# Linear-attention block with multi-scale depthwise convolution and top-two routed feed-forward

A Trainium2 kernel in raw Bass, and a series of changes to it. Each change is traced through the code, then its result is given.

The kernel pipelines eight images through steps. In step s it normalises and projects image s, runs convolution and attention parts of images s-1 and s-2, and runs the routed feed-forward of image s-3. For each kind of step, `schedule` builds one list of items, and the tensor, scalar and pool engines walk that list in order, while the vector engine runs the depthwise taps and a few small tasks at fixed positions. Most matrix results pass through the two PSUM banks `wbk[0]` and `wbk[1]`: `bank_filled` tells the scalar engine that a bank is ready, and `bank_drained` tells the tensor engine that it is free again. Wait values come from the lists themselves: `FIL` gives an item's fill number, `NF` the fills of a step, and `taps_done` and `base_done` the tap counts. Some taps are taken off the vector engine as `base` items, which the scalar engine scales (`tap_scaled`) and the pool adds into `dwo` (`tap_added`).

## The inputs

The reference program's inputs, by name, type and shape:

~~~text
x: float32 [8, 256, 32, 32]
L0_conv_qkv_w: float32 [768, 256, 1, 1]
L0_conv_agg_dw_w: float32 [768, 1, 5, 5]
L0_conv_agg_pw_w: float32 [768, 8, 1, 1]
L0_conv_proj_w: float32 [256, 512, 1, 1]
L0_conv_bn_gamma: float32 [256]
L0_conv_bn_beta: float32 [256]
L0_conv_bn_mean: float32 [256]
L0_conv_bn_var: float32 [256]
L0_ffn_router_w: float32 [11, 256]
L0_ffn_W1: float32 [6, 256, 341]
L0_ffn_b1: float32 [6, 341]
L0_ffn_W2: float32 [6, 341, 256]
L0_ffn_b2: float32 [6, 256]
~~~

## The kernel

This version passes the check below. Parts that the changes do not touch are left out, as marked.

~~~python
import numpy as np
from contextlib import ExitStack
import concourse.bass as bass
from concourse import mybir
F32 = mybir.dt.float32
F16 = mybir.dt.float16
U32 = mybir.dt.uint32
ALU = mybir.AluOpType
ACT = mybir.ActivationFunctionType
AX_X = mybir.AxisListType.X
P = 128
B, C, HH, WW = 8, 256, 32, 32
T = HH * WW
CT = C // P
QKV = 3 * C
QT = QKV // P
DIM = 8
TAPS = 5
E, F = 6, 341
FT = (E * F + P - 1) // P
NP_ = 11
CH = 512
NCH = T // CH
TT = T // P
HG = P // DIM
RD = P + HG
WB = 2
GB = 4
LAG = 3
X_SCALE, W_SCALE, G_SCALE = 256.0, 64.0, 16.0
LN_C_EPS, LN_T_EPS, ATT_EPS, BN_EPS = 1e-6, 1e-5, 1e-15, 1e-5
CENTER = (TAPS // 2) * TAPS + TAPS // 2
LAST_TAP = CENTER + 1
BASE_TAPS = [CENTER + TAPS, CENTER - TAPS, CENTER - 1, CENTER + 2 * TAPS, CENTER - 2 * TAPS, CENTER - 2]
def base_taps(first, m):
    return (0 if m < 2 else len(BASE_TAPS)) if first else 3
def tap_order(first, pair):
    skip = BASE_TAPS[:base_taps(first, 2 * pair)] + [CENTER, LAST_TAP]
    return [CENTER] + [t for t in range(TAPS * TAPS) if t not in skip] + [LAST_TAP, None]
def tap_ops(first, pair):
    return sum(2 * len(tap_order(first, p)) for p in range(pair))
def schedule(a, d, c, f):
    o = []
    features = list(range(NCH * FT)) if f else []
    todo = list(features)
    def second(k):
        n = features[k]
        o.append(("second", n))
        if n % FT == FT - 1:
            o.append(("final", n // FT))
    def ffn(k):
        for _ in range(k):
            if todo:
                k = len(features) - len(todo)
                n = todo.pop(0)
                o.append(("ffn", n))
                if k > 0:
                    o.append(("gsplit", n - 1))
                if k >= LAG:
                    second(k - LAG)
    def with_base(items):
        for item in items:
            o.append(item)
            o.extend(waiting[:at_a_time])
            del waiting[:at_a_time]
    def qkv(m):
        with_base(("qkv", m, ch) for ch in range(NCH))
    def agg(*ms):
        o.extend(("agg", m, ch) for m in ms for ch in range(NCH))
    first = d and not c
    waiting = [("base", 1, m, i) for m in range(2, QT) for i in range(base_taps(first, m))] if d else []
    at_a_time = 6 if first else 1
    def spread_out(items, every):
        for n, item in enumerate(items):
            o.append(item)
            if n % every == every - 1:
                ffn(1)
# ... lines 78 to 116 left out
    if d:
        spread_out([("tok", t) for t in range(2, TT)], 1)
        with_base([("kv", 0, 0), ("kv", 0, 1)])
        o.append(("mask", 0))
    if c:
        o.extend([("stats", 1, 0), ("rnorm", 1)])
    ffn(1)
    if d:
        spread_out([("att", 0, t) for t in range(TT)], 1)
        o.append(("scale", 0))
    if c:
        o.extend([("rbc", 1, ch) for ch in range(NCH)] + [("apply", 1)])
    ffn(2)
    if d:
        o.extend(("back", 0, ch, g) for ch in range(NCH) for g in range(2))
    if c:
        o.extend([("high", 1), ("low", 1)])
    ffn(1)
    if c:
        o.append(("usum",))
    if a:
        qkv(0)
        qkv(1)
    if c:
        o.append(("logits",))
    ffn(1)
    o.extend(waiting)
    if d:
        agg(0, 1)
    waiting = [("base", 0, m, i) for m in range(2) for i in range(base_taps(not d, m))] if a else []
    ffn(2)
    if a:
        qkv(2)
    if d:
        with_base(("agg", m, ch) for m in (2, 3) for ch in range(NCH))
    o.extend(waiting)
    if c and not a:
        o.append(("exp",))
    ffn(len(todo))
    if f:
        o.append(("gsplit", features[-1]))
        second(len(features) - LAG)
    for ch in range(NCH):
        if a:
            o.append(("qkv", 3, ch))
        if f:
            second(len(features) - LAG + 1 + ch)
    if c and a:
        o.append(("exp",))
    return o
BANKED = ("qkv", "agg", "kv", "stats", "rbc", "att", "back", "proj", "tok", "logits", "ffn")
def fills(order):
    return {it: n for n, it in enumerate([it for it in order if it[0] in BANKED])}
def past(s, k):
    return not isinstance(s, int) or s >= k
def build(nc, x, w_qkv, w_dw, w_pw, w_proj, bn, bn_rows, w_router, w1, b1, w2, b2, parts, out):
    with ExitStack() as ctx:
        def sb(name, shape, dt=F32):
            return ctx.enter_context(nc.sbuf_tensor(name, shape, dt))
        def sem(name):
            return ctx.enter_context(nc.semaphore(name))
# ... lines 178 to 234 left out
        dacc = ctx.enter_context(nc.psum_tensor("dacc", [P, 2, T], F32))
        acc = ctx.enter_context(nc.psum_tensor("acc", [P, CT, CH], F32))
        wbk = [ctx.enter_context(nc.psum_tensor(f"wbk{i}", [P, CH], F32)) for i in range(WB)]
# ... lines 238 to 288 left out
        SEED = 4
        NB = CT * NCH
        ROUTE = 13
        block = ctx.enter_context(nc.Block())
        KINDS = [(1, 0, 0, 0), (1, 1, 0, 0), (1, 1, 1, 0), (1, 1, 1, 1), (0, 1, 1, 1), (0, 0, 1, 1), (0, 0, 0, 1)]
        FULL = KINDS[3]
        ORD = {k: schedule(*k) for k in KINDS}
        FIL = {k: fills(o) for k, o in ORD.items()}
        NF = {k: len(f) for k, f in FIL.items()}
        assert all(n % WB == 0 for n in NF.values()) and B % 2 == 0
        def tail(kind, s, it):
            before = FULL if kind == FULL and past(s, 4) else KINDS[KINDS.index(kind) - 1]
            return NF[before] - (FIL[before][it] + 1)
        def is_first(j):
            return isinstance(j, int) and j == 0
        def taps_done(j, pair):
            if is_first(j):
                return tap_ops(True, pair)
            return j * tap_ops(False, QT // 2) + (tap_ops(True, QT // 2) - tap_ops(False, QT // 2)
                                                  + tap_ops(False, pair))
        def base_done(j, m):
            def before(first, m):
                return sum(base_taps(first, i) for i in range(m))
            if is_first(j):
                return before(True, m)
            return j * before(False, QT) + (before(True, QT) - before(False, QT) + before(False, m))
        def drained_qkv(kind, s, base, d, m):
            if d == 1 and m < 4:
                return base - tail(kind, s, ("qkv", m, NCH - 1))
            return base + (FIL[kind]["qkv", m, NCH - 1] + 1)
        def clip(tap):
            dy, dx = tap // TAPS - TAPS // 2, tap % TAPS - TAPS // 2
            oy, iy, ny = max(0, -dy), max(0, dy), HH - abs(dy)
            ox, ix, nx = max(0, -dx), max(0, dx), WW - abs(dx)
            return (slice(oy, oy + ny), slice(ox, ox + nx)), (slice(iy, iy + ny), slice(ix, ix + nx))
        def run_steps(eng, step, peeled=4):
            base = 0
            for s in range(peeled):
                step(KINDS[min(s, 3)], s, s % 2, base)
                base += NF[KINDS[min(s, 3)]]
            pairs = (B - 4) // 2
            with eng.Fori(0, pairs) as it:
                step(FULL, it * 2 + peeled, peeled % 2, it * (2 * NF[FULL]) + base)
                step(FULL, it * 2 + (peeled + 1), 1 - peeled % 2, it * (2 * NF[FULL]) + (base + NF[FULL]))
            base += 2 * pairs * NF[FULL]
            for s in range(peeled + 2 * pairs, B + 3):
                kind = KINDS[max(3, 4 + s - B)]
                step(kind, s, s % 2, base)
                base += NF[kind]
        @block.sync
        def _(sp):
# ... lines 340 to 359 left out
            def step(kind, s, par, base):
# ... lines 361 to 364 left out
                if kind[3]:
                    jf = s - 3
                    yr = yrs[1 - par]
                    for c in range(NCH):
                        sp.wait_ge(out_made, jf * NB + (SEED + (c + 1) * CT))
                        sp.dma_start(out[bass.ds(jf, 1), :, c * CH:(c + 1) * CH].rearrange("o (k p) n -> p (o k) n", p=P),
                                     yr[:, :, c * CH:(c + 1) * CH]).then_inc(out_stored, 16)
                    if not isinstance(s, int) or s <= B:
                        sp.wait_ge(out_stored, jf * (16 * NCH) + 16 * NCH)
                        sp.dma_start(yr[:], x[bass.ds(s - 1, 1)].rearrange("o (k p) n -> p (o k) n", p=P)
                                     ).then_inc(yr_loaded, 16)
            run_steps(sp, step, peeled=3)
            sp.wait_ge(out_stored, B * NCH * 16)
        @block.tensor
        def _(pe):
            pe.wait_ge(wq_loaded, 16)
            pe.wait_ge(mean_made, 1)
            for dst, lo, hi in ((wbk[0][:, :], 0, CH), (wbk[1][:, 0:QKV - CH], CH, QKV)):
                for k in range(CT):
                    last = nc.tensor.matmul(dst, mean_w[:], wqr[:, k, lo:hi], start=(k == 0), stop=(k == CT - 1))
            last.then_inc(q_means, 1)
            pe.wait_ge(w1_loaded, 32)
            af = dacc[:].rearrange("p a (b n) -> p (a b) n", n=CH)
            for n in range(FT * P // CH):
# ... lines 389 to 393 left out
            last.then_inc(w1_means, 1)
            pe.wait_ge(q_centred, 4)
            pe.wait_ge(consts_made, 1)
            def step(kind, s, par, base):
                j = s - 2
                jf = s - 3
                n = 0
                if kind == KINDS[1]:
                    pe.wait_ge(weights_ready, 1)
                for it in ORD[kind]:
                    what = it[0]
                    if what == "second":
                        second(kind, jf, base, it[1])
                        continue
                    if what not in BANKED:
                        continue
                    if not isinstance(base, int) or base + n - (WB - 1) > 0:
                        pe.wait_ge(bank_drained, base + (n - (WB - 1)))
                    b = wbk[n % WB]
                    n += 1
                    if what == "qkv":
                        m, c = it[1:]
                        if m == 0 and c == 0:
                            pe.wait_ge(low_made[0], s * 2 + 2)
                            if kind == KINDS[0]:
                                pe.wait_ge(q_split, 1)
                        last = split_product(b[:], wqh, wql, xh, xl, m, c)
                    elif what == "agg":
                        m, c = it[1:]
                        if m % 2 == 0 and c == 0:
                            jj = j if m == 4 else s - 1
                            pe.wait_ge(taps, taps_done(jj, m // 2 + 1))
                        if m < 2:
                            last = nc.tensor.matmul(b[:], pw[:, m, :], dwo[:, m, c * CH:(c + 1) * CH],
# ... lines 428 to 433 left out
                    elif what == "tok":
                        t = it[1]
                        if t == 0:
                            pe.wait_ge(bank_drained, base + (FIL[kind]["qkv", 5, NCH - 1] + 1))
                        for i in range(4):
                            last = nc.tensor.transpose(b[:, i * P:(i + 1) * P], qkvs[:, 2 + i, t * P:(t + 1) * P],
                                                       ident[:])
                    elif what == "kv":
                        h, g = it[1:]
                        if g == 0:
                            src = ("agg", 5, NCH - 1) if h else ("tok", TT - 1)
                            pe.wait_ge(bank_drained, base + (FIL[kind][src] + 1))
                        for t in range(TT):
                            last = nc.tensor.matmul(b[:, 0:P + 1], kt[:, t, g, :], vt[:, t, g, 0:P + 1],
                                                    start=(t == 0), stop=(t == TT - 1))
                    elif what == "att":
                        h, t = it[1:]
                        if t == 0:
                            pe.wait_ge(kvm_made[h], (s - 1 - h) * 4 + 4)
                            if h == 0:
                                pe.wait_ge(q_relued, s * 2)
                        for g in range(2):
                            last = nc.tensor.matmul(b[:, g * RD:(g + 1) * RD], qr[:, g, t * P:(t + 1) * P],
                                                    kvm[:, g, :], start=True, stop=True)
                    elif what == "back":
                        h, c, g = it[1:]
                        if g == 0:
                            pe.wait_ge(att_scaled[h], (s - 1 - h) * 2 + (c + 1))
                        for i in range(CH // P):
                            last = nc.tensor.transpose(b[:, i * P:(i + 1) * P], kt[:, c * (CH // P) + i, g, :],
                                                       ident[:])
                    elif what == "proj":
                        c, m = it[1:]
                        if c == 0 and m == 0:
                            pe.wait_ge(bank_drained, base + (FIL[kind]["back", 1, NCH - 1, 1] + 1))
                        for k in range(2 * CT):
                            last = nc.tensor.matmul(b[:], wp[:, k, m * P:(m + 1) * P],
                                                    (ac, qr)[k // CT][:, k % CT, c * CH:(c + 1) * CH],
                                                    start=(k == 0), stop=(k == 2 * CT - 1))
                    elif what == "stats":
# ... lines 474 to 476 left out
                        for q in src:
                            pe.wait_ge(summed[L], jj * 2 + (q + 1))
                            data = rb[:, :] if q == 0 else nrm[:, 0, :]
                            for t in range(TT):
                                last = nc.tensor.matmul(b[:, q * TT + t:q * TT + t + 1], data[:, t * P:(t + 1) * P],
                                                        mean_w[:, 0:1], start=True, stop=True)
                    elif what == "rbc":
                        L, c = it[1:]
                        if c == 0:
                            pe.wait_ge(diag_made[L], (s if L == 0 else j) + 1)
                        last = nc.tensor.matmul(b[:], spread[:], rb[:, c * CH:(c + 1) * CH], start=True, stop=True)
                    elif what == "logits":
                        pe.wait_ge(u_made, j * 2 + 2)
                        for k in range(CT):
                            last = nc.tensor.matmul(b[:, 0:NP_], us[:, k:k + 1].to_broadcast([P, P]), rws[:, k, :],
                                                    start=(k == 0), stop=(k == CT - 1))
                    elif what == "ffn":
                        f = it[1]
                        c, t = f // FT, f % FT
                        if f == 0:
                            pe.wait_ge(low_made[1], jf * 2 + 2)
                        last = split_product(b[:], w1h, w1l, ths[1 - par], tls[1 - par], t, c)
                    last.then_inc(bank_filled, 1)
            def split_product(dst, wh, wl, dh, dl, m, c):
                parts = [(w, d, k) for w, d in ((wh, dh), (wh, dl), (wl, dh)) for k in range(CT)]
                for i, (w, d, k) in enumerate(parts):
                    last = nc.tensor.matmul(dst, w[:, k, m * P:(m + 1) * P], d[:, k, c * CH:(c + 1) * CH],
                                            start=(i == 0), stop=(i == len(parts) - 1))
                return last
            def second(kind, jf, base, f):
                c, t = f // FT, f % FT
                pe.wait_ge(g_low, jf * (NCH * FT) + (f + 1))
                if t == 0:
                    pe.wait_ge(acc_drained, jf * NB + (SEED + c * CT))
                for m in range(CT):
                    for i, (w, d) in enumerate(((w2h, gh), (w2h, gl), (w2l, gh))):
                        last = nc.tensor.matmul(acc[:, m, :], w[:, t, m * P:(m + 1) * P], d[:, f % GB, :],
                                                start=(t == 0 and i == 0), stop=(t == FT - 1 and i == 2),
                                                skip_group_check=True)
                if t == FT - 1:
                    last.then_inc(summed_up, 1)
            run_steps(pe, step)
        @block.scalar
        def _(act):
            act.wait_ge(consts_made, 1)
            act.sem_inc(acc_drained, SEED)
            def step(kind, s, par, base):
# ... lines 524 to 527 left out
                if kind == KINDS[1]:
                    act.wait_ge(weights_ready, 1)
                for it in ORD[kind]:
                    what = it[0]
                    if what == "weights":
                        if it[1] == 0:
                            act.wait_ge(q_centred, 4)
                            nc.scalar.activation(wqh[:], wqr, ACT.Copy, scale=W_SCALE).then_inc(q_high, 1)
                            act.wait_ge(setup_dve, 2)
                            nc.scalar.activation(bnr[:, 1, :], bnr[:, 1, :], ACT.Sqrt).then_inc(bn_root, 1)
                            nc.scalar.activation(bnc[:, 3, :], bnc[:, 3, :], ACT.Sqrt).then_inc(bn_root, 1)
                        else:
                            act.wait_ge(w1_centred, 4)
                            nc.scalar.activation(w1h[:], w1r, ACT.Copy, scale=W_SCALE).then_inc(w_high, 1)
                            act.wait_ge(w2_loaded, 32)
                            for i in range(2):
                                nc.scalar.activation(w2h[:, i * (FT // 2):(i + 1) * (FT // 2)], w2r[i], ACT.Copy,
                                                     scale=W_SCALE).then_inc(w_high, 1)
                        continue
                    if what == "base":
# ... lines 548 to 552 left out
                        if i == 0:
                            act.wait_ge(bank_drained, drained_qkv(kind, s, base, d, m))
                            (oy, ox), (iy, ix) = clip(BASE_TAPS[0])
                            d3 = dwo[:, m, :].rearrange("p (y x) -> p y x", x=WW)
                            ins = nc.scalar.activation(d3[:, oy, :], x3[:, iy, :], ACT.Copy, scale=w)
                        else:
                            if not (is_first(jj) and done == 0 and i == 1):
                                act.wait_ge(tap_added, done + (i - 1))
                            ins = nc.scalar.activation(tapb[:, i % 2, :], qkvs[:, m, :], ACT.Copy, scale=w)
                        ins.then_inc(tap_scaled, 1)
                        continue
                    if what == "high":
                        L = it[1]
                        for m in range(CT):
                            act.wait_ge(normed[L], (j if L else s) * 2 + (m + 1))
                            nc.scalar.activation((ths[par] if L else xh)[:, m, :], nrm[:, m, :], ACT.Copy
                                                 ).then_inc(high_made[L], 1)
                        continue
                    if what == "gsplit":
                        f = it[1]
                        if f == 0:
                            act.wait_ge(route, jf * ROUTE + ROUTE)
                        act.wait_ge(bank_drained, base + (FIL[kind]["ffn", f] + 1))
                        w = ewg[1 - par][:, f % FT:f % FT + 1]
                        nc.scalar.activation(gh[:, f % GB, :], hb[:, f % GB, :], ACT.Copy, scale=w).then_inc(g_high, 1)
                        continue
                    if what == "squares":
                        L = it[1]
                        if L == 0:
                            act.wait_ge(x_loaded, s * 16 + 16)
                        for m in range(CT):
                            if L == 1:
                                act.wait_ge(y_made, j * NB + NB)
                            elif past(s, 3):
                                act.wait_ge(low_made[1], s * 2 - 4)
                            nc.scalar.activation(nrm[:, m, :], (xa, yr)[L][:, m, :], ACT.Square).then_inc(squared[L], 1)
                        continue
# ... lines 590 to 593 left out
                    if what == "usum":
                        for m in range(CT):
                            act.wait_ge(normed[1], j * 2 + 2)
                            if m:
                                act.wait_ge(u_made, j * 2 + m)
                            nc.scalar.activation(rb[:, :], nrm[:, m, :], ACT.Copy, scale=1.0 / (T * X_SCALE),
                                                 accum_out=us[:, m:m + 1]).then_inc(u_made, 1)
                        continue
                    if what == "exp":
                        act.wait_ge(max_made, j + 1)
                        nc.scalar.activation(ex[:, 0:NP_], lg[:, 0:NP_], ACT.Exp, bias=rt[:, 0:1],
                                             accum_out=rt[:, 1:2]).then_inc(exp_made, 1)
                        nc.scalar.activation(rt[:, 2:4], mx[:, 0:2], ACT.Exp, bias=rt[:, 0:1]).then_inc(exp_made, 1)
                        continue
                    if what == "final":
                        c = it[1]
                        act.wait_ge(summed_up, jf * NCH + (c + 1))
                        for m in range(CT):
                            if c == 0 and kind[2]:
                                act.wait_ge(y_made, j * NB + NB)
                            act.wait_ge(out_made, jf * NB + (SEED + c * CT + m - 1))
                            nc.scalar.activation(sum_b[:, m, :], acc[:, m, :], ACT.Identity,
                                                 scale=1.0 / (W_SCALE * G_SCALE),
                                                 bias=obs[1 - par][:, m:m + 1]).then_inc(acc_drained, 1)
                        continue
                    if what not in BANKED:
                        continue
                    act.wait_ge(bank_filled, base + (n + 1))
                    b = wbk[n % WB]
                    n += 1
                    if what == "qkv":
                        m, c = it[1:]
                        if c == 0 and m % 2 == 0:
                            if m == 4 and past(s, 2):
                                act.wait_ge(taps, taps_done(j, 3))
                            if m < 4 and past(s, 1):
                                act.wait_ge(taps, taps_done(s - 1, m // 2 + 1))
                            if m == 0 and past(s, 1):
                                act.wait_ge(q_relued, s * 2)
                        last = nc.scalar.activation(qkvs[:, m, c * CH:(c + 1) * CH], b[:], ACT.Copy,
                                                    scale=1.0 / (X_SCALE * W_SCALE))
# ... lines 635 to 655 left out
                        last = nc.scalar.activation(den[:, t, :, :], bt[:, :, P:RD], ACT.Copy, bias=ATT_EPS)
                    elif what == "back":
                        h, c, g = it[1:]
                        last = nc.scalar.activation((ac, qr)[h][:, g, c * CH:(c + 1) * CH], b[:], ACT.Copy)
                    elif what == "proj":
                        c, m = it[1:]
                        if c > 0:
                            act.wait_ge(y_made, j * NB + (c * CT + m - 1))
                        elif kind[3]:
                            act.wait_ge(out_made, jf * NB + SEED)
                        last = nc.scalar.activation(sum_b[:, m, :], b[:], ACT.Identity, bias=pbias[:, m:m + 1])
                    elif what == "stats":
                        L, i = it[1:]
                        if L == 0:
                            last = nc.scalar.activation(st[0][:, i, :], b[:, i * TT:(i + 1) * TT], ACT.Copy)
                        else:
                            last = nc.scalar.activation(st[1][:].rearrange("p a b -> p (a b)"), b[:, 0:2 * TT], ACT.Copy)
                    elif what == "rbc":
                        L, c = it[1:]
# ... lines 675 to 677 left out
                    elif what == "ffn":
                        f = it[1]
                        last = nc.scalar.activation(hb[:, f % GB, :], b[:], ACT.Gelu, bias=b1s[:, f % FT:f % FT + 1],
                                                    scale=1.0 / (X_SCALE * W_SCALE))
                    last.then_inc(bank_drained, 1)
            run_steps(act, step)
        @block.gpsimd
        def _(pool):
            chain = [0]
            def after(ins):
                chain[0] += 1
                ins.then_inc(setup_pool, 1)
                pool.wait_ge(setup_pool, chain[0])
            nc.gpsimd.memset(mean_w[:], 1.0 / C).then_inc(mean_made, 1)
            after(nc.gpsimd.memset(ident[:], 0.0))
# ... lines 693 to 708 left out
            def norm_sums(L, s, jj, src):
                if L == 0:
                    pool.wait_ge(x_loaded, jj * 16 + 16)
                else:
                    pool.wait_ge(y_made, jj * NB + NB)
                if past(s, 3):
                    pool.wait_ge(u_made, s * 2 - 4)
                nc.gpsimd.tensor_tensor(rb[:, :], src[:, 0, :], src[:, 1, :], ALU.add).then_inc(summed[L], 1)
                pool.wait_ge(squared[L], jj * 2 + 2)
                nc.gpsimd.tensor_tensor(nrm[:, 0, :], nrm[:, 0, :], nrm[:, 1, :], ALU.add).then_inc(summed[L], 1)
# ... lines 719 to 735 left out
            def norm_apply(L, src, kind, base):
                pool.wait_ge(bank_drained, base + (FIL[kind]["rbc", L, NCH - 1] + 1))
                for m in range(CT):
                    nc.gpsimd.tensor_tensor(nrm[:, m, :], src[:, m, :], rb[:, :], ALU.mult).then_inc(normed[L], 1)
            def mask_kv(h, kind, base):
                pool.wait_ge(bank_drained, base + (FIL[kind]["kv", h, 1] + 1))
                pool.sem_inc(pool_gate, 1)
                for g in range(2):
                    nc.gpsimd.tensor_tensor(kvm[:, g, 0:P], kvr[:, g, 0:P], blk[:], ALU.mult).then_inc(kvm_made[h], 1)
                    nc.gpsimd.tensor_scalar(kvm[:, g, P:RD], hm[:], kvr[:, g, P:P + 1], 0.0, ALU.mult, ALU.add
                                            ).then_inc(kvm_made[h], 1)
            def scale_att(h, jj):
                for c in range(NCH):
                    pool.wait_ge(rden_made[h], jj * 2 + (c + 1))
                    tl = slice(c * (CH // P), (c + 1) * (CH // P))
                    v = kt[:, tl].rearrange("p t g (h i) -> p (t g h) i", i=DIM)
                    r = den[:, tl].rearrange("p t g h -> p (t g h)").unsqueeze(2).to_broadcast([P, CH // P * 2 * HG, DIM])
                    nc.gpsimd.tensor_tensor(v, v, r, ALU.mult).then_inc(att_scaled[h], 1)
            def lows(L, jj, high, low):
                for m in range(CT):
                    pool.wait_ge(high_made[L], jj * 2 + (m + 1))
                    nc.gpsimd.tensor_tensor(low[:, m, :], nrm[:, m, :], high[:, m, :], ALU.subtract
                                            ).then_inc(low_made[L], 1)
            def step(kind, s, par, base):
                j = s - 2
                jf = s - 3
                for it in ORD[kind]:
# ... lines 763 to 765 left out
                    elif what == "base":
                        d, m, i = it[1:]
                        done = base_done(s - d, m)
                        pool.wait_ge(tap_scaled, done + (i + 1))
                        d3 = dwo[:, m, :].rearrange("p (y x) -> p y x", x=WW)
                        if i == 0:
                            pool.sem_inc(pool_gate, 1)
                            ins = nc.gpsimd.memset(d3[:, HH - 1:HH, :], 0.0)
                        else:
                            pool.wait_ge(tap_added, done + i)
                            (oy, ox), (iy, ix) = clip(BASE_TAPS[i])
                            t3 = tapb[:, i % 2, :].rearrange("p (y x) -> p y x", x=WW)
                            ins = nc.gpsimd.tensor_tensor(d3[:, oy, ox], d3[:, oy, ox], t3[:, iy, ix], ALU.add)
                        ins.then_inc(tap_added, 1)
                    elif what == "low":
                        L = it[1]
# ... lines 782 to 784 left out
                    elif what == "apply":
                        L = it[1]
# ... lines 787 to 791 left out
                    elif what == "proj":
                        c, m = it[1:]
                        if c == 0 and m == 0:
                            pool.wait_ge(yr_loaded, j * 16 + 16)
                        pool.wait_ge(bank_drained, base + (FIL[kind][it] + 1))
                        v = yrs[par][:, m, c * CH:(c + 1) * CH]
                        nc.gpsimd.tensor_tensor(v, v, sum_b[:, m, :], ALU.add).then_inc(y_made, 1)
                    elif what == "final":
                        c = it[1]
                        for m in range(CT):
                            pool.wait_ge(acc_drained, jf * NB + (SEED + c * CT + m + 1))
                            v = yrs[1 - par][:, m, c * CH:(c + 1) * CH]
                            nc.gpsimd.tensor_tensor(v, v, sum_b[:, m, :], ALU.add).then_inc(out_made, 1)
                    elif what == "gsplit":
                        f = it[1]
                        pool.wait_ge(g_high, jf * (NCH * FT) + (f + 1))
                        pool.sem_inc(pool_gate, 1)
                        nc.gpsimd.tensor_scalar(hb[:, f % GB, :], hb[:, f % GB, :], ewg[1 - par][:, f % FT:f % FT + 1],
                                                0.0, ALU.mult, ALU.add).then_inc(g_scaled, 1)
                        pool.wait_ge(g_scaled, jf * (NCH * FT) + (f + 1))
                        nc.gpsimd.tensor_tensor(gl[:, f % GB, :], hb[:, f % GB, :], gh[:, f % GB, :], ALU.subtract
                                                ).then_inc(g_low, 1)
            run_steps(pool, step)
        @block.vector
        def _(dve):
            dve.wait_ge(q_means, 1)
            for k in range(CT):
                nc.vector.tensor_tensor(wqr[:, k, 0:CH], wqr[:, k, 0:CH], wbk[0][:], ALU.subtract).then_inc(q_centred, 1)
                nc.vector.tensor_tensor(wqr[:, k, CH:QKV], wqr[:, k, CH:QKV], wbk[1][:, 0:QKV - CH], ALU.subtract
# ... lines 821 to 859 left out
            def rden_task(h, c, j, par, kind, base):
                dve.wait_ge(bank_drained, base + (FIL[kind]["att", h, (c + 1) * (CH // P) - 1] + 1))
                tl = slice(c * (CH // P), (c + 1) * (CH // P))
                nc.vector.reciprocal(den[:, tl], den[:, tl]).then_inc(rden_made[h], 1)
            def max_task(j, drained):
                dve.wait_ge(bank_drained, drained)
                dve.sem_inc(dve_gate, 1)
                nc.vector.max(mx[:], lg[:]).then_inc(route, 1)
                dve.wait_ge(route, j * ROUTE + 1)
                dve.sem_inc(dve_gate, 1)
                nc.vector.max_index(ix[:], mx[:], lg[:]).then_inc(route, 1)
                nc.vector.tensor_scalar(rt[:, 0:1], mx[:, 0:1], -1.0, None, ALU.mult).then_inc(max_made, 1)
            def route_task(j):
                dve.wait_ge(exp_made, j * 2 + 2)
                nc.vector.reciprocal(rt[:, 4:5], rt[:, 1:2]).then_inc(route, 1)
                dve.wait_ge(route, j * ROUTE + 3)
                nc.vector.tensor_scalar(rt[:, 6:8], rt[:, 2:4], rt[:, 4:5], None, ALU.mult, ALU.add,
                                        accum_out=rt[:, 8:9]).then_inc(route, 1)
                nc.vector.tensor_copy(rt[:, 12:14], ix[:, 0:2]).then_inc(route, 1)
                dve.wait_ge(route, j * ROUTE + 5)
                nc.vector.reciprocal(rt[:, 9:10], rt[:, 8:9]).then_inc(route, 1)
                dve.wait_ge(route, j * ROUTE + 6)
                nc.vector.tensor_scalar(rt[:, 10:12], rt[:, 6:8], rt[:, 9:10], None, ALU.mult).then_inc(route, 1)
                dve.wait_ge(route, j * ROUTE + 7)
                for i in range(2):
                    ins = nc.vector.tensor_scalar(wsel[:, i, :], iota11[:], rt[:, 12 + i:13 + i], rt[:, 10 + i:11 + i],
                                                  ALU.is_equal, ALU.mult)
                ins.then_inc(route, 1)
                dve.wait_ge(route, j * ROUTE + 8)
                nc.vector.tensor_tensor(wsel[:, 0, :], wsel[:, 0, :], wsel[:, 1, :], ALU.add).then_inc(route, 1)
                dve.wait_ge(route, j * ROUTE + 9)
            def ew_task(j, par):
                nc.vector.tensor_tensor(ewt[:], pws[:], wsel[:, 0, :].unsqueeze(1).to_broadcast([P, FT + E, NP_]),
                                        ALU.mult).then_inc(ew_chain, 1)
                dve.wait_ge(ew_chain, j * 2 + 1)
                nc.vector.reduce_sum(ewr[:], ewt[:], axis=AX_X).then_inc(ew_chain, 1)
                dve.wait_ge(ew_chain, j * 2 + 2)
                nc.vector.scalar_tensor_tensor(out=ews[par][:], in0=ewr[:], scalar=1e-6, in1=ewr[:],
                                               op0=ALU.is_gt, op1=ALU.mult).then_inc(route, 1)
                dve.wait_ge(route, j * ROUTE + 10)
                nc.vector.tensor_tensor(obt[:], b2s[:], ews[par][:, FT:FT + E].unsqueeze(1).to_broadcast([P, CT, E]),
                                        ALU.mult).then_inc(route, 1)
                dve.wait_ge(route, j * ROUTE + 11)
                nc.vector.reduce_sum(obs[par][:], obt[:], axis=AX_X).then_inc(route, 1)
                dve.wait_ge(route, j * ROUTE + 12)
                nc.vector.tensor_scalar(ewg[par][:], ews[par][:], G_SCALE, None, ALU.mult).then_inc(route, 1)
            def route_tasks(j, par):
                route_task(j)
                ew_task(j, par)
            DIVIDE = {44: (2, 1, 0), 47: (2, 1, 1), 104: (1, 0, 0), 107: (1, 0, 1)}
            CARRIED = {8: "max", 16: "route"}
            OWN = {128: "max", 136: "route"}
            def small_tasks(n, kind, s, par, base):
                j = s - 2
                if n in DIVIDE and kind[DIVIDE[n][0]]:
                    rden_task(DIVIDE[n][1], DIVIDE[n][2], j, par, kind, base)
                if n in CARRIED and kind[3]:
                    if CARRIED[n] == "max":
                        max_task(j - 1, base - tail(kind, s, ("logits",)))
                    else:
                        route_tasks(j - 1, 1 - par)
                if n in OWN and kind[2] and not kind[0]:
                    if OWN[n] == "max":
                        max_task(j, base + (FIL[kind]["logits",] + 1))
                    else:
                        route_tasks(j, par)
            def step(kind, s, par, base):
# ... lines 927 to 935 left out
                for pair in range(QT // 2):
                    for tap in tap_order(first, pair):
                        for m in (2 * pair, 2 * pair + 1):
# ... lines 939 to 946 left out
                            elif tap == CENTER:
# ... lines 948 to 953 left out
                                else:
                                    dve.wait_ge(bank_drained, drained_qkv(kind, s, base, 1, m))
                                    ins = nc.vector.tensor_scalar(dacc[:, m % 2, :], qkvs[:, m, :], w, None, ALU.mult)
                            else:
# ... lines 958 to 980 left out
def kernel(x, L0_conv_qkv_w, L0_conv_agg_dw_w, L0_conv_agg_pw_w, L0_conv_proj_w, L0_conv_bn_gamma, L0_conv_bn_beta,
# ... lines 982 to 984 left out
    def by_part(a):
        a = np.asarray(a)
        return a.reshape(C // DIM, 3, DIM, -1).transpose(1, 0, 2, 3).reshape(QKV, -1)
# ... lines 988 to 1012 left out
    args = [nc.dram_tensor(n, a.shape, F32, kind="ExternalInput").ap() for n, a in arrays.items()]
    out = nc.dram_tensor("out", (B, C, T), F32, kind="ExternalOutput").ap()
# ... lines 1015 to 1018 left out
~~~

## The check

Each version is built for the chip and then run in the instruction-level simulator with its race detector on. The run must end, and the outputs must be finite and agree with the reference within bounds. A version can fail by a data race (a PSUM bank conflict among them), a semaphore race, a deadlock, NaN or inf, wrong values, a read of memory that it has not written, or a refusal by the build. The simulator fills memory that was never written with NaN and refuses most reads of bytes that still belong to an earlier tile.

## Change 1, to the kernel above

~~~diff
--- before.py
+++ after.py
@@ -31,7 +31,7 @@
 LN_C_EPS, LN_T_EPS, ATT_EPS, BN_EPS = 1e-6, 1e-5, 1e-15, 1e-5
 CENTER = (TAPS // 2) * TAPS + TAPS // 2
 LAST_TAP = CENTER + 1
-BASE_TAPS = [CENTER + TAPS, CENTER - TAPS, CENTER - 1, CENTER + 2 * TAPS, CENTER - 2 * TAPS, CENTER - 2]
+BASE_TAPS = [CENTER + TAPS, CENTER - TAPS, CENTER - 1, CENTER + 2 * TAPS, CENTER - 2 * TAPS]
 def base_taps(first, m):
     return (0 if m < 2 else len(BASE_TAPS)) if first else 3
 def tap_order(first, pair):
@@ -41,23 +41,20 @@
     return sum(2 * len(tap_order(first, p)) for p in range(pair))
 def schedule(a, d, c, f):
     o = []
-    features = list(range(NCH * FT)) if f else []
-    todo = list(features)
-    def second(k):
-        n = features[k]
+    todo = list(range(NCH * FT)) if f else []
+    def second(n):
         o.append(("second", n))
         if n % FT == FT - 1:
             o.append(("final", n // FT))
     def ffn(k):
         for _ in range(k):
             if todo:
-                k = len(features) - len(todo)
                 n = todo.pop(0)
                 o.append(("ffn", n))
-                if k > 0:
+                if n > 0:
                     o.append(("gsplit", n - 1))
-                if k >= LAG:
-                    second(k - LAG)
+                if n >= LAG:
+                    second(n - LAG)
     def with_base(items):
         for item in items:
             o.append(item)
@@ -132,6 +129,8 @@
     if c:
         o.extend([("high", 1), ("low", 1)])
     ffn(1)
+    if a:
+        qkv(0)
     if c:
         o.append(("usum",))
     if a:
@@ -154,13 +153,13 @@
         o.append(("exp",))
     ffn(len(todo))
     if f:
-        o.append(("gsplit", features[-1]))
-        second(len(features) - LAG)
+        o.append(("gsplit", NCH * FT - 1))
+        second(NCH * FT - LAG)
     for ch in range(NCH):
         if a:
             o.append(("qkv", 3, ch))
         if f:
-            second(len(features) - LAG + 1 + ch)
+            second(NCH * FT - LAG + 1 + ch)
     if c and a:
         o.append(("exp",))
     return o
~~~

The change shortens `BASE_TAPS` to five entries, uses plain feature numbers in `schedule`, and adds a `qkv(0)` call ahead of `usum`. Two things are to be checked: whether each `("base", 1, m, i)` item follows the drain of `("qkv", m, NCH - 1)` on the scalar engine, and whether `NF[kind]` and `FIL[kind]` count every increment of `bank_filled` and `bank_drained` in a step.

With five taps, `("base", 1, 5, 0)` is position 15 of `waiting`. Six entries go behind each `qkv` item, so it lands behind `("qkv", 5, 0)` and ahead of `("qkv", 5, 1)`, whose drain completes the `qkvs` row it reads. That is a fault, but of step 1's list; the end of step 0 comes first.

In step 0 the items `("qkv", 0, 0)` and `("qkv", 0, 1)` are listed twice. Both engines count every listed item, while `fills` builds a dictionary, so `NF[KINDS[0]]`, call it N, counts them once. N + 2 fills are made, and step 1 starts with `base` = N. N is even, so the last two fills, N and N + 1, put `("qkv", 3, 0)` in `wbk[0]` and `("qkv", 3, 1)` in `wbk[1]`.

Step 1's first fill takes `wbk[0]` and needs N + 1 drains. `pe.wait_ge(bank_drained, base + (n - (WB - 1)))` asks for N - 1, fewer than fill N + 1 already awaited. The tensor engine writes `wbk[0]` unordered with the scalar engine's read of `("qkv", 3, 0)`, a bank collision in the Trainium skill's page "PSUM — Partial Sum Buffer".

Verdict: it fails with a data race.

Result: the version failed with a data race.

~~~text
PsumBankConflict: PSUM bank conflict (core 0): Activation READ(wbk0) and the earlier PE WRITE(wbk0) both use PSUM bank 6, partitions 0-31, and nothing orders them: the earlier instruction is PE instruction #97 and engine Activation is only synchronized with PE instructions through #86. Two engines may not access one 2048-byte PSUM bank within the same 32-partition quadrant at the same time, reads included and whether or not their bytes overlap (here partitions 0-127 on PE and 0-127 on Activation): the bank is one single-ported RAM per partition and the hardware does not arbitrate. On trn2 the NEFF runs to completion and NRT reports TRAINIUM_NC_ERROR_TYPE_PSUM_COLLISION (NRT_EXEC_COMPLETED_WITH_ERR, code 1004), a colliding read can return corrupted data and a colliding Activation or DVE write is mostly dropped; measured for every pairing of a PE write, an Activation read or write and a DVE read or write in one block, clean across quadrants and across banks. Order the two with a semaphore wait, or put them on different banks. (neuron-cc's scheduler fences such pairs, in a pass concourse does not run; Tile serializes the accesses to each PSUM bank.)
[cut]
~~~

## Change 2, to the kernel above

This one passes the check and is taken as given; a later change starts from it.

~~~diff
--- before.py
+++ after.py
@@ -28,10 +28,12 @@
 GB = 4
 LAG = 3
 X_SCALE, W_SCALE, G_SCALE = 256.0, 64.0, 16.0
+EARLY = 0
 LN_C_EPS, LN_T_EPS, ATT_EPS, BN_EPS = 1e-6, 1e-5, 1e-15, 1e-5
 CENTER = (TAPS // 2) * TAPS + TAPS // 2
 LAST_TAP = CENTER + 1
-BASE_TAPS = [CENTER + TAPS, CENTER - TAPS, CENTER - 1, CENTER + 2 * TAPS, CENTER - 2 * TAPS, CENTER - 2]
+BASE_TAPS = [CENTER + TAPS, CENTER - TAPS, CENTER - 1, CENTER + 2 * TAPS, CENTER - 2 * TAPS, CENTER - 2,
+             CENTER + TAPS + 1, CENTER - TAPS - 1]
 def base_taps(first, m):
     return (0 if m < 2 else len(BASE_TAPS)) if first else 3
 def tap_order(first, pair):
@@ -41,21 +43,24 @@
     return sum(2 * len(tap_order(first, p)) for p in range(pair))
 def schedule(a, d, c, f):
     o = []
-    features = list(range(NCH * FT)) if f else []
+    first_f = EARLY if f and not d and c else 0
+    last_f = EARLY if f and d and not a else 0
+    features = [(0, n) for n in range(first_f, NCH * FT)] if f else []
+    features += [(1, n) for n in range(last_f)]
     todo = list(features)
     def second(k):
-        n = features[k]
-        o.append(("second", n))
+        e, n = features[k]
+        o.append(("second", n, e))
         if n % FT == FT - 1:
             o.append(("final", n // FT))
     def ffn(k):
         for _ in range(k):
-            if todo:
+            if todo and (todo[0][0] == 0 or o.count(("exp",))):
                 k = len(features) - len(todo)
-                n = todo.pop(0)
-                o.append(("ffn", n))
+                e, n = todo.pop(0)
+                o.append(("ffn", n, e))
                 if k > 0:
-                    o.append(("gsplit", n - 1))
+                    o.append(("gsplit", features[k - 1][1], features[k - 1][0]))
                 if k >= LAG:
                     second(k - LAG)
     def with_base(items):
@@ -154,7 +159,7 @@
         o.append(("exp",))
     ffn(len(todo))
     if f:
-        o.append(("gsplit", features[-1]))
+        o.append(("gsplit", features[-1][1], features[-1][0]))
         second(len(features) - LAG)
     for ch in range(NCH):
         if a:
@@ -321,6 +326,9 @@
             oy, iy, ny = max(0, -dy), max(0, dy), HH - abs(dy)
             ox, ix, nx = max(0, -dx), max(0, dx), WW - abs(dx)
             return (slice(oy, oy + ny), slice(ox, ox + nx)), (slice(iy, iy + ny), slice(ix, ix + nx))
+        def final_first(kind):
+            o = ORD[kind]
+            return kind[3] and o.index(("final", 0)) < o.index(("proj", 0, 0))
         def run_steps(eng, step, peeled=4):
             base = 0
             for s in range(peeled):
@@ -403,7 +411,7 @@
                 for it in ORD[kind]:
                     what = it[0]
                     if what == "second":
-                        second(kind, jf, base, it[1])
+                        second(kind, jf + it[2], base, it[1])
                         continue
                     if what not in BANKED:
                         continue
@@ -491,11 +499,12 @@
                             last = nc.tensor.matmul(b[:, 0:NP_], us[:, k:k + 1].to_broadcast([P, P]), rws[:, k, :],
                                                     start=(k == 0), stop=(k == CT - 1))
                     elif what == "ffn":
-                        f = it[1]
+                        f, e = it[1:]
                         c, t = f // FT, f % FT
                         if f == 0:
-                            pe.wait_ge(low_made[1], jf * 2 + 2)
-                        last = split_product(b[:], w1h, w1l, ths[1 - par], tls[1 - par], t, c)
+                            pe.wait_ge(low_made[1], (jf + e) * 2 + 2)
+                        of = 1 - par if e == 0 else par
+                        last = split_product(b[:], w1h, w1l, ths[of], tls[of], t, c)
                     last.then_inc(bank_filled, 1)
             def split_product(dst, wh, wl, dh, dl, m, c):
                 parts = [(w, d, k) for w, d in ((wh, dh), (wh, dl), (wl, dh)) for k in range(CT)]
@@ -569,11 +578,11 @@
                                                  ).then_inc(high_made[L], 1)
                         continue
                     if what == "gsplit":
-                        f = it[1]
+                        f, e = it[1:]
                         if f == 0:
-                            act.wait_ge(route, jf * ROUTE + ROUTE)
-                        act.wait_ge(bank_drained, base + (FIL[kind]["ffn", f] + 1))
-                        w = ewg[1 - par][:, f % FT:f % FT + 1]
+                            act.wait_ge(route, (jf + e) * ROUTE + ROUTE)
+                        act.wait_ge(bank_drained, base + (FIL[kind]["ffn", f, e] + 1))
+                        w = ewg[1 - par if e == 0 else par][:, f % FT:f % FT + 1]
                         nc.scalar.activation(gh[:, f % GB, :], hb[:, f % GB, :], ACT.Copy, scale=w).then_inc(g_high, 1)
                         continue
                     if what == "squares":
@@ -609,7 +618,7 @@
                         c = it[1]
                         act.wait_ge(summed_up, jf * NCH + (c + 1))
                         for m in range(CT):
-                            if c == 0 and kind[2]:
+                            if c == 0 and kind[2] and not final_first(kind):
                                 act.wait_ge(y_made, j * NB + NB)
                             act.wait_ge(out_made, jf * NB + (SEED + c * CT + m - 1))
                             nc.scalar.activation(sum_b[:, m, :], acc[:, m, :], ACT.Identity,
~~~

## Change 3, on top of change 2

~~~diff
--- before.py
+++ after.py
@@ -128,12 +128,9 @@
     ffn(1)
     if d:
         spread_out([("att", 0, t) for t in range(TT)], 1)
-        o.append(("scale", 0))
     if c:
         o.extend([("rbc", 1, ch) for ch in range(NCH)] + [("apply", 1)])
     ffn(2)
-    if d:
-        o.extend(("back", 0, ch, g) for ch in range(NCH) for g in range(2))
     if c:
         o.extend([("high", 1), ("low", 1)])
     ffn(1)
@@ -147,7 +144,9 @@
     ffn(1)
     o.extend(waiting)
     if d:
+        o.append(("scale", 0))
         agg(0, 1)
+        o.extend(("back", 0, ch, g) for ch in range(NCH) for g in range(2))
     waiting = [("base", 0, m, i) for m in range(2) for i in range(base_taps(not d, m))] if a else []
     ffn(2)
     if a:
@@ -671,7 +670,7 @@
                         if c > 0:
                             act.wait_ge(y_made, j * NB + (c * CT + m - 1))
                         elif kind[3]:
-                            act.wait_ge(out_made, jf * NB + SEED)
+                            act.wait_ge(out_made, jf * NB + SEED + CT * final_first(kind))
                         last = nc.scalar.activation(sum_b[:, m, :], b[:], ACT.Identity, bias=pbias[:, m:m + 1])
                     elif what == "stats":
                         L, i = it[1:]
@@ -812,12 +811,12 @@
                             v = yrs[1 - par][:, m, c * CH:(c + 1) * CH]
                             nc.gpsimd.tensor_tensor(v, v, sum_b[:, m, :], ALU.add).then_inc(out_made, 1)
                     elif what == "gsplit":
-                        f = it[1]
-                        pool.wait_ge(g_high, jf * (NCH * FT) + (f + 1))
+                        f, e = it[1:]
+                        pool.wait_ge(g_high, (jf + e) * (NCH * FT) + (f + 1))
                         pool.sem_inc(pool_gate, 1)
-                        nc.gpsimd.tensor_scalar(hb[:, f % GB, :], hb[:, f % GB, :], ewg[1 - par][:, f % FT:f % FT + 1],
+                        nc.gpsimd.tensor_scalar(hb[:, f % GB, :], hb[:, f % GB, :], ewg[1 - par if e == 0 else par][:, f % FT:f % FT + 1],
                                                 0.0, ALU.mult, ALU.add).then_inc(g_scaled, 1)
-                        pool.wait_ge(g_scaled, jf * (NCH * FT) + (f + 1))
+                        pool.wait_ge(g_scaled, (jf + e) * (NCH * FT) + (f + 1))
                         nc.gpsimd.tensor_tensor(gl[:, f % GB, :], hb[:, f % GB, :], gh[:, f % GB, :], ALU.subtract
                                                 ).then_inc(g_low, 1)
             run_steps(pool, step)
@@ -915,7 +914,7 @@
             def route_tasks(j, par):
                 route_task(j)
                 ew_task(j, par)
-            DIVIDE = {44: (2, 1, 0), 47: (2, 1, 1), 104: (1, 0, 0), 107: (1, 0, 1)}
+            DIVIDE = {44: (2, 1, 0), 47: (2, 1, 1), 112: (1, 0, 0), 115: (1, 0, 1)}
             CARRIED = {8: "max", 16: "route"}
             OWN = {128: "max", 136: "route"}
             def small_tasks(n, kind, s, par, base):
~~~

The change moves the `scale` and `back` items to either side of `agg(0, 1)`, shifts two `DIVIDE` positions to 112 and 115, and adds the image offset and `final_first` to several waits. Two things are to be checked: whether the vector engine reaches 112 and 115 without needing work queued behind `back`, and whether `kt` and `ac` remain intact until their later reads.

The tap operations number 52 + 36 + 36 = 124 for the first image and 3 × 46 = 138 for the others, so 112 and 115 exist and lie in pair 2. `rden_task` there waits for `att` drains, listed well before `scale`. The pool holds at `("scale", 0)` until both reciprocals are made, but `o.extend(waiting)` has put every remaining `("base", 1, m, i)` ahead of it. `agg(0, 1)` waits for `taps_done(s - 1, 1)`, pair 0 only. What stands behind `back` are base items and `qkv` 2 and 3 of image s, `agg` of pair 1, the rest of the feed-forward and `exp`. The taps of this step are those of image s-1, and `exp` is needed at 136, after 115. No circle closes.

`kt` is scaled in place and read by `back` after `att_scaled`. The banked items now between are `rbc`, `ffn`, `qkv`, `logits` and `agg(0, 1)`. `tok` shows that m = 2 to 5 are the parts kept by token; m = 0 and 1 are queries, read by channel from `qr`. `agg` 2 and 3 still follow `back`.

`ac` of the previous image is read by `proj`, which precedes `("stats", 1, 0)` and so the moved `back`. The new `ac` is read by the next step's `proj`, behind that step's `("back", 1, NCH - 1, 1)` drain.

Verdict: it passes the check.

Result: the version passed the check.

## Change 4, on top of change 3

~~~diff
--- before.py
+++ after.py
@@ -32,8 +32,7 @@
 LN_C_EPS, LN_T_EPS, ATT_EPS, BN_EPS = 1e-6, 1e-5, 1e-15, 1e-5
 CENTER = (TAPS // 2) * TAPS + TAPS // 2
 LAST_TAP = CENTER + 1
-BASE_TAPS = [CENTER + TAPS, CENTER - TAPS, CENTER - 1, CENTER + 2 * TAPS, CENTER - 2 * TAPS, CENTER - 2,
-             CENTER + TAPS + 1, CENTER - TAPS - 1]
+BASE_TAPS = [CENTER + TAPS, CENTER - TAPS, CENTER - 1, CENTER + 2 * TAPS, CENTER - 2 * TAPS, CENTER - 2]
 def base_taps(first, m):
     return (0 if m < 2 else len(BASE_TAPS)) if first else 3
 def tap_order(first, pair):
@@ -128,9 +127,12 @@
     ffn(1)
     if d:
         spread_out([("att", 0, t) for t in range(TT)], 1)
+        o.append(("scale", 0))
     if c:
         o.extend([("rbc", 1, ch) for ch in range(NCH)] + [("apply", 1)])
     ffn(2)
+    if d:
+        o.extend(("back", 0, ch, g) for ch in range(NCH) for g in range(2))
     if c:
         o.extend([("high", 1), ("low", 1)])
     ffn(1)
@@ -144,9 +146,7 @@
     ffn(1)
     o.extend(waiting)
     if d:
-        o.append(("scale", 0))
         agg(0, 1)
-        o.extend(("back", 0, ch, g) for ch in range(NCH) for g in range(2))
     waiting = [("base", 0, m, i) for m in range(2) for i in range(base_taps(not d, m))] if a else []
     ffn(2)
     if a:
@@ -164,7 +164,7 @@
         if a:
             o.append(("qkv", 3, ch))
         if f:
-            second(len(features) - LAG + 1 + ch)
+            second(NCH * FT - LAG + 1 + ch)
     if c and a:
         o.append(("exp",))
     return o
@@ -914,7 +914,7 @@
             def route_tasks(j, par):
                 route_task(j)
                 ew_task(j, par)
-            DIVIDE = {44: (2, 1, 0), 47: (2, 1, 1), 112: (1, 0, 0), 115: (1, 0, 1)}
+            DIVIDE = {44: (2, 1, 0), 47: (2, 1, 1), 104: (1, 0, 0), 107: (1, 0, 1)}
             CARRIED = {8: "max", 16: "route"}
             OWN = {128: "max", 136: "route"}
             def small_tasks(n, kind, s, par, base):
~~~

The change returns `BASE_TAPS` to six entries, puts `scale`, `back` and the `DIVIDE` positions back in their earlier places, and indexes the closing `second` calls by `NCH * FT`. Two things are to be checked: whether `NCH * FT` equals `len(features)` in every kind that has `f`, and whether base items, six at a time, follow the `qkv` drains they wait for.

`EARLY` is 0, so `first_f` and `last_f` are 0 in every kind. FT is (2046 + 127) // 128 = 16, and `features` has NCH × FT = 32 entries wherever `f` holds. `ffn` calls `second` for 0 to 28, the line after the last `gsplit` for 29, and the closing loop for 32 - 3 + 1 + ch, which is 30 and 31. Each feature is summed once, and `final` follows 15 and 31.

Six taps give the first image 24 base items, with chains starting at 0, 6, 12, 18. The four `qkv` items take one chain each: m = 4 lands behind `("qkv", 5, 0)` and so behind `("qkv", 4, 1)`, and m = 5 lands behind `("qkv", 5, 1)`. Later images have 12 items, placed singly behind the four `qkv` items, with m = 4 from position 6 and m = 5 from 9, beyond those four. For m below 4 the drain belongs to the previous step.

`base_done(0, QT)` is 24, and `tap_order` leaves 52 + 40 + 40 = 132 operations, later 138, all above 107. `("scale", 0)` and the four `("back", 0, ch, g)` items stand once in each list with `d`, behind the `att` drains that 104 and 107 wait for.

Verdict: it passes the check.

Result: the version passed the check.

## Change 5, on top of change 3

~~~diff
--- before.py
+++ after.py
@@ -128,9 +128,12 @@
     ffn(1)
     if d:
         spread_out([("att", 0, t) for t in range(TT)], 1)
+        o.append(("scale", 0))
     if c:
         o.extend([("rbc", 1, ch) for ch in range(NCH)] + [("apply", 1)])
     ffn(2)
+    if d:
+        o.extend(("back", 0, ch, g) for ch in range(NCH) for g in range(2))
     if c:
         o.extend([("high", 1), ("low", 1)])
     ffn(1)
@@ -914,7 +917,7 @@
             def route_tasks(j, par):
                 route_task(j)
                 ew_task(j, par)
-            DIVIDE = {44: (2, 1, 0), 47: (2, 1, 1), 112: (1, 0, 0), 115: (1, 0, 1)}
+            DIVIDE = {44: (2, 1, 0), 47: (2, 1, 1), 120: (1, 0, 0), 123: (1, 0, 1)}
             CARRIED = {8: "max", 16: "route"}
             OWN = {128: "max", 136: "route"}
             def small_tasks(n, kind, s, par, base):
~~~

The change inserts `("scale", 0)` and the `("back", 0, ch, g)` items after the `att` items while keeping the later ones, and moves two `DIVIDE` positions to 120 and 123. Two things are to be checked: whether `kt` is multiplied by `den` once per image with `att_scaled` counted accordingly, and whether `NF[kind]` equals the number of `bank_drained` increments in a step.

Step 1's list now holds `("scale", 0)` twice. In `scale_att`, `nc.gpsimd.tensor_tensor(v, v, r, ALU.mult)` reads and writes the same half of `kt`. The vector engine posts `rden_made[0]` twice per image, at 120 and 123 of 124 operations. For image 0 the first `scale` waits for 1 and 2, and the second `scale` waits for 1 and 2 again, both already reached. `scale_att` has no wait on `att_scaled`.

The second multiply of half 0 therefore reads `kt` without waiting for the first multiply that wrote it. The Trainium skill's page "GPSIMD Engine Reference" says that completion gates only what waits on the instruction's semaphore and does not hold back the next Pool instruction. A chip is harmed too: even in order, the half is multiplied by the reciprocals in `den` twice, and `att_scaled[0]` reaches 4 where `back` counts 2 per image.

The four `("back", 0, ch, g)` items are doubled as well. `fills` keeps one key for each, so `NF[KINDS[1]]` is four below the drains made. That shortage enters `base` only from step 2, so the unordered access to `kt` in step 1 is met first.

Verdict: it fails with a data race.

Result: the version failed with a data race.

~~~text
RaceCondition: Single-core race (core 0)
READ(kt) without proper synchronization with prior op WRITE(kt) which is Pool instruction #79, but this READ is only synchronized with Pool instructions through #78.
Prior Instruction I-9152 :  PL TensorTensor wait:S[rden_made0]>=1 out=[dt.float32@kt_set:[[2048, 128], [1, 1024]]] in=[dt.float32@kt_set:[[2048, 128], [1, 1024]], dt.float32@den_set:[[256, 128], [1, 128], [0, 8]]] op=AluOpType.mult  update:S[att_scaled0]++1
Current Instruction I-9156 :  PL TensorTensor wait:S[rden_made0]>=1 out=[dt.float32@kt_set:[[2048, 128], [1, 1024]]] in=[dt.float32@kt_set:[[2048, 128], [1, 1024]], dt.float32@den_set:[[256, 128], [1, 128], [0, 8]]] op=AluOpType.mult  update:S[att_scaled0]++1
~~~

## Change 6, on top of change 3

~~~diff
--- before.py
+++ after.py
@@ -28,7 +28,7 @@
 GB = 4
 LAG = 3
 X_SCALE, W_SCALE, G_SCALE = 256.0, 64.0, 16.0
-EARLY = 0
+EARLY = 12
 LN_C_EPS, LN_T_EPS, ATT_EPS, BN_EPS = 1e-6, 1e-5, 1e-15, 1e-5
 CENTER = (TAPS // 2) * TAPS + TAPS // 2
 LAST_TAP = CENTER + 1
@@ -128,9 +128,12 @@
     ffn(1)
     if d:
         spread_out([("att", 0, t) for t in range(TT)], 1)
+        o.append(("scale", 0))
     if c:
         o.extend([("rbc", 1, ch) for ch in range(NCH)] + [("apply", 1)])
     ffn(2)
+    if d:
+        o.extend(("back", 0, ch, g) for ch in range(NCH) for g in range(2))
     if c:
         o.extend([("high", 1), ("low", 1)])
     ffn(1)
@@ -144,9 +147,7 @@
     ffn(1)
     o.extend(waiting)
     if d:
-        o.append(("scale", 0))
         agg(0, 1)
-        o.extend(("back", 0, ch, g) for ch in range(NCH) for g in range(2))
     waiting = [("base", 0, m, i) for m in range(2) for i in range(base_taps(not d, m))] if a else []
     ffn(2)
     if a:
@@ -498,12 +499,11 @@
                             last = nc.tensor.matmul(b[:, 0:NP_], us[:, k:k + 1].to_broadcast([P, P]), rws[:, k, :],
                                                     start=(k == 0), stop=(k == CT - 1))
                     elif what == "ffn":
-                        f, e = it[1:]
+                        f = it[1]
                         c, t = f // FT, f % FT
                         if f == 0:
-                            pe.wait_ge(low_made[1], (jf + e) * 2 + 2)
-                        of = 1 - par if e == 0 else par
-                        last = split_product(b[:], w1h, w1l, ths[of], tls[of], t, c)
+                            pe.wait_ge(low_made[1], jf * 2 + 2)
+                        last = split_product(b[:], w1h, w1l, ths[1 - par], tls[1 - par], t, c)
                     last.then_inc(bank_filled, 1)
             def split_product(dst, wh, wl, dh, dl, m, c):
                 parts = [(w, d, k) for w, d in ((wh, dh), (wh, dl), (wl, dh)) for k in range(CT)]
@@ -914,7 +914,7 @@
             def route_tasks(j, par):
                 route_task(j)
                 ew_task(j, par)
-            DIVIDE = {44: (2, 1, 0), 47: (2, 1, 1), 112: (1, 0, 0), 115: (1, 0, 1)}
+            DIVIDE = {44: (2, 1, 0), 47: (2, 1, 1), 104: (1, 0, 0), 107: (1, 0, 1)}
             CARRIED = {8: "max", 16: "route"}
             OWN = {128: "max", 136: "route"}
             def small_tasks(n, kind, s, par, base):
~~~

The change sets `EARLY` to 12, restores the earlier `scale`, `back` and `DIVIDE` positions, and drops the image offset from the tensor engine's `ffn` branch. Two things are to be checked: whether `("final", 1)` overwrites `sum_b` only after the pool's `proj` reads where `final_first` holds, and whether `ffn` items with `e` of 1 read `ths` and `tls` of their own image.

The scalar engine writes `sum_b` in `proj` and `final`, and the pool reads it. Where `final_first` holds, `("final", 0)` skips `y_made`, and `("final", 1)` waits for `summed_up` and `out_made`, not for `y_made`. But `squares` with L = 1 carries `act.wait_ge(y_made, j * NB + NB)`, all four `proj` adds, and stands ahead of `("stats", 1, 0)`, which needs it. `("final", 1)` follows feature 31, summed in the closing loop or, in kind (0, 1, 1, 1), after `exp`. The scalar engine has passed that wait by then, so `sum_b` is safe.

Kind (0, 1, 1, 1) is step 8: `jf` = 5, `par` = 0, and `last_f` = 12 adds (1, 0) to (1, 11), features of image 6. `high` writes `ths[par]` for image `j` = 6, so `ths[0]` is image 6 and `ths[1]` is image 5. The branch now reads `ths[1 - par]` and `tls[1 - par]` for every item.

Twelve of the 16 hidden tiles of image 6's first chunk thus come from image 5. `gsplit` weights them with image 6's `ewg[par]`, and `second` sums them into image 6. Step 9 starts at feature 12, so they are never recomputed, and the first 512 positions of image 6 are wrong.

Verdict: it gives wrong values.

Result: the version gave wrong values.

~~~text
output 0 (8, 256, 32, 32): relative error 9.774e-02 (under 2e-2 is asked for); farthest at (6, 78, 3, 20): 0.9127305746078491 for -1.0782885551452637
~~~
